# A change to a kernel

A Trainium2 kernel in raw Bass. Each change is traced through the code before it is run; then its result is given, and at the end why.

## The inputs

From the reference program:

~~~python
kernel_name = 'mk_adj_resnorm_d2_adj_r2_4769e9'
~~~

The reference program's inputs, by name, type and shape:

~~~text
x: float32 [32, 256, 128]
adj: int32 [32, 256, 256]
L0_gnn_W: float32 [128, 128]
L0_gnn_b: float32 [128]
L0_gnn_a: float32 [64, 1]
L1_gnn_W1: float32 [64, 128]
L1_gnn_b1: float32 [64]
L1_gnn_g1: float32 [64]
L1_gnn_be1: float32 [64]
L1_gnn_W2: float32 [1, 64]
L1_gnn_b2: float32 [1]
L1_gnn_Wg: float32 [128, 128]
L1_gnn_bg: float32 [128]
L1_gnn_gg: float32 [128]
L1_gnn_beg: float32 [128]
L1_gnn_Wt: float32 [128, 256]
L1_gnn_bt: float32 [128]
~~~

## The kernel

This version passes the check below. Parts that the changes do not touch are left out, as marked.

~~~python
from contextlib import ExitStack
import concourse.bass as bass
from concourse import mybir
ALU = mybir.AluOpType
ACT = mybir.ActivationFunctionType
AX = mybir.AxisListType
F32 = mybir.dt.float32
I32 = mybir.dt.int32
P = 128
EPS = 1e-5
MASKED = -float(2 ** 53)
ABS_BITS = 0x7FFFFFFF
def gnn_pair_kernel(nc, x, adj, W0, b0, a0, W1, b1, g1, be1, W2, b2, Wg, bg, gg, beg, Wt, bt, out):
    B, N, C = x.shape
    O = W1.shape[0]
    DH = a0.shape[0] // 2
    H = C // DH
    NT = N // P
    TILES = B * NT
    HALF = N // 2
    RING = N + HALF
    GI = 16
    CH = GI * HALF
    BANK = 512
    CHUNKS = N // GI
    PAIRS = CHUNKS // 2
    ND = 4
    HC = CH // 2
    KEPT_EVEN = (3, 7)
    REDONE = [k for k in range(PAIRS) if k not in KEPT_EVEN]
    KEPT = [(k, tp) for k in range(PAIRS) for tp in range(2) if tp or k in KEPT_EVEN]
    NK, NR, KB = len(KEPT), len(REDONE), 5
    ACT_ODD = (3,)
    MASK_AT = 6
    EVENS, ODDS, SQUARES = 0, B * PAIRS + 1, 2 * B * PAIRS + 1
    WIN = 2 * (PAIRS - 1)
    assert NK % KB == 0 and NR % 2 == 0
    assert N == 2 * P and C == P and 2 * O == P and CHUNKS == 16 and HC == 2 * BANK
    scratch = nc.dram_tensor("ring_scores", (B, N * HALF), F32)
    kept = nc.dram_tensor("kept_h", (B, NK, P, HC), F32)
    with ExitStack() as ctx:
# ... lines 42 to 45 left out
        def sem(name):
            return ctx.enter_context(nc.semaphore(name))
        rows = sb("rows", [P, TILES, C])
        ring = sb("ring", [P, B * RING])
        yt = sb("yt", [P, B * N])
        diff = sb("diff", [P, ND, CH])
# ... lines 52 to 54 left out
        w1t = sb("w1t", [P, O])
        w0v = sb("w0v", [P, C + H])
        wgt = sb("wgt", [P, P])
        wtt = sb("wtt", [P, 3, P])
        par = sb("par", [P, 64])
# ... lines 60 to 68 left out
        btb = sb("btb", [P, C])
# ... lines 70 to 72 left out
        pt = ring[:, 8192:8192 + NT * H * N].rearrange("p (t h n) -> p t h n", t=NT, h=H)
        xi = [diff[:, 0, q * 256:(q + 1) * 256].rearrange("p (t c) -> p t c", t=NT) for q in range(2)]
        xit = [diff[:, 0, 512 + q * 256:512 + (q + 1) * 256] for q in range(2)]
        hval = [diff[:, 0, 1024 + q * 256:1280 + q * 256].rearrange("p (t c) -> p t c", t=NT) for q in range(2)]
        sums = diff[:, 1, 0:2 * N]
        attn = diff[:, 1, 768:768 + N]
        rden = diff[:, 1, 560:560 + NT * H]
        first_of_head = diff[:, 1, 576:576 + H]
        ones = diff[:, 1, 512:544]
# ... lines 82 to 87 stand in the diff
        sring = sb("sring", [P, BANK])
        prob = sb("prob", [P, NT, N])
        probt = sb("probt", [P, NT, N])
        agg = sb("agg", [P, NT, C])
# ... lines 92 to 101 stand in the diff
        hp = ps[1][:, 0:NT * (C + H)].rearrange("p (t n) -> p t n", t=NT)
        outp = ps[1][:, 512:768]
        denp = ps[1][:, 768:1024]
        rowp = ps[1][:, 512:768]
        denr = ps[1][:, 768:768 + NT * H]
        ptp = [ps[2], ps[3]]
        hps = ps
        srp = ps[2][:, 0:BANK]
        scp = ps[2][:, BANK:2 * BANK]
        ppt = ps[3][:, 0:BANK]
        agp = ps[3][:, BANK:BANK + 256]
        yp = ps[3][:, BANK + 256:2 * BANK]
        w_loaded = sem("w_loaded")
        ident_zero = sem("ident_zero")
# ... lines 116 to 122 stand in the diff
        v_ready = sem("v_ready")
        v_copied = sem("v_copied")
        cb_ready = sem("cb_ready")
        cb_copied = sem("cb_copied")
        b0b_loaded = sem("b0b_loaded")
        xi_loaded = [sem(f"xi_loaded_{q}") for q in range(2)]
        adj_loaded = [sem(f"adj_loaded_{q}") for q in range(2)]
# ... lines 130 to 133 left out
        hp_ready = sem("hp_ready")
        hval_ready = sem("hval_ready")
        ei_read = sem("ei_read")
# ... lines 137 to 178 left out
        par_loaded = sem("par_loaded")
# ... lines 180 to 183 left out
        b_h = sem("b_h")
        b_copy = sem("b_copy")
        b_kept = sem("b_kept")
        sr_ready = sem("sr_ready")
# ... lines 188 to 205 left out
        y_copied = sem("y_copied")
# ... lines 207 to 215 left out
        xs_ready = sem("xs_ready")
        xs_ready_act = sem("xs_ready_act")
        o_ready = sem("o_ready")
        r_ready = sem("r_ready")
# ... lines 220 to 226 left out
        def ring_ap(off, dims):
            return bass.AP(ring, off, [[B * RING, P]] + dims)
        def pair_windows(b, j):
            k, tp = j // 2, j % 2
            base = b * RING + HALF * tp + 8 * k
            step = HALF // 2
            xj = ring_ap(base + 1, [[step, 2], [1, 8], [1, HALF]])
            xi_ = ring_ap(base, [[step, 2], [1, 8], [0, HALF]])
            return xj, xi_
        def odds_before(b, k):
            return b * (PAIRS - len(ACT_ODD)) + k - sum(a < k for a in ACT_ODD)
# ... lines 238 to 241 left out
        def _(sp):
            rows_in = x.rearrange("b n c -> (b n) c").rearrange("(t p) c -> p t c", p=P)
            def load_l0(b, q):
                if not isinstance(b, int) or b >= 2:
                    sp.wait_ge(xit_ready, b - 1)
                    sp.wait_ge(em_ready, 2 * b - 2)
                sp.dma_start(xi[q], x[b, :, :].rearrange("(t p) c -> p t c", p=P)).then_inc(xi_loaded[q], 16)
                sp.dma_start(adjt[:, q, :].rearrange("p (t n) -> p t n", t=NT),
                             adj[b, :, :].rearrange("(t p) n -> p t n", p=P)).then_inc(adj_loaded[q], 16)
            load_l0(0, 0)
            load_l0(1, 1)
# ... lines 253 to 258 stand in the diff
            def keep(b, i):
                sp.wait_ge(kept_copied, b * NK + i + 1)
                sp.dma_start(kept[b, i, :, :], tokeep[i % KB]).then_inc(kept_stored[i % KB], 16)
            with sp.Fori(0, B) as b:
                for i in range(NK):
                    keep(b, i)
            for q in range(KB):
                sp.wait_ge(kept_stored[q], 16 * B * NK // KB)
            sp.wait_ge(params_ready, 1)
            def load_kept(b, i, free):
                if not free:
                    ago, last = (0, i - KB) if i >= KB else (1, i - KB + NK)
                    sp.wait_ge(sr_ready, (b - ago) * PAIRS + KEPT[last][0] + 1)
                sp.dma_start(keptb[i % KB], kept[b, i, :, :]).then_inc(kept_loaded[i % KB], 16)
            def load_adj2(b, first):
                if not first:
                    sp.wait_ge(sc_masked, b)
                sp.dma_start(adjt[:, 0, :].rearrange("p (t n) -> p t n", t=NT),
                             adj[b, :, :].rearrange("(t p) n -> p t n", p=P)).then_inc(adj2_loaded, 16)
            def store_scores(b):
                sp.wait_ge(sr_copied, b + 1)
                for t in range(4):
                    sp.dma_start(scratch[b, t * (N // 4) * HALF:(t + 1) * (N // 4) * HALF].rearrange("(p n) -> p n", p=16),
                                 sring[32 * t:32 * t + 16, :]).then_inc(sr_stored, 16)
            def load_blocks(b, first):
                sp.wait_ge(sr_stored, 64 * (b + 1))
                if not first:
                    sp.wait_ge(sc_ready, b)
                else:
                    sp.wait_ge(ub_zero, 1)
                base = b * (N * HALF)
                for n, (off, width) in enumerate([(0, P - 1), (P - 1, P), (P * (HALF - 1) + N - 1, P),
                                                  (P * (HALF - 1) + P - 1, P)]):
                    dst = ub[:, n, P - width:P]
                    sp.dma_start(dst, bass.AP(scratch, base + off, [[HALF - 1, P], [1, width]])).then_inc(u_loaded, 16)
            def graph(b, lead=False, first=False):
                for k in range(PAIRS):
# ... lines 296 to 307 left out
            with sp.Fori(2, B) as b:
# ... lines 309 to 312 left out
            def store(g, q):
                sp.wait_ge(on_ready, g + 1)
                sp.wait_ge(on_ready_act, g + 1)
                sp.dma_start(out.rearrange("b n c -> (b n) c")[bass.ds(g * 4 * P, 4 * P), :].rearrange("(t p) c -> p t c", p=P),
                             onorm[q].rearrange("p (t c) -> p t c", t=4)).then_inc(out_stored[q], 16)
            with sp.Fori(0, TILES // 4 - 3, 4) as g:
                for q in range(4):
                    store(g + q, q)
            for q in range(4):
                sp.wait_ge(out_stored[q], 4 * (TILES // 4))
        @block.gpsimd
        def _(pool):
            nc.gpsimd.memset(ident[:, :], 0.0).then_inc(ident_zero, 1)
# ... lines 326 to 331 stand in the diff
                last = nc.gpsimd.affine_select(out=band[:, n, :], in_=band[:, n, :], compare_op=ALU.is_ge, fill=0.0,
                                               base=base, pattern=[[step, P]], channel_multiplier=cm)
            last.then_inc(band_ready, 1)
            nc.gpsimd.memset(ub[:, :, :], 0.0).then_inc(ub_zero, 1)
            nc.gpsimd.memset(first_of_head, 0.0).then_inc(pick_zero, 1)
            pool.wait_ge(pick_zero, 1)
            nc.gpsimd.affine_select(out=first_of_head, in_=first_of_head, compare_op=ALU.not_equal, fill=1.0, base=0,
                                    pattern=[[-DH, H]], channel_multiplier=1).then_inc(pick_ready, 1)
            def mask_blocks(b):
                pool.wait_ge(u_loaded, 64 * (b + 1))
                nc.gpsimd.tensor_tensor(ub[:, :, :], ub[:, :, :], band[:, :, :], ALU.mult).then_inc(u_masked, 1)
# ... lines 343 to 379 stand in the diff
            def exps(b, q, t, first=False):
                if t == 0:
                    act.wait_ge(bias_ready, b + 1)
                    if not first:
                        act.wait_ge(pt_ready, 2 * b - 2)
                for h in range(H):
                    c = slice(t * 1024 + h * N, t * 1024 + (h + 1) * N)
                    nc.scalar.activation(ex[q][:, c], em[q][:, c], ACT.Exp, bias=l0s[q][:, 4, t, h:h + 1])
                    last = nc.scalar.activation(em[q][:, c], em[q][:, c], ACT.Exp, scale=0.2,
                                                bias=l0s[q][:, 5, t, h:h + 1])
                last.then_inc(exp_done, 1)
            def copy_weights(b, t, first=False):
# ... lines 392 to 394 left out
                nc.scalar.activation(pt[:, :, :, t * P:(t + 1) * P],
                                     ptp[t][:, :].rearrange("p (j h n) -> p j h n", j=NT, h=H),
# ... lines 397 to 417 left out
            with act.Fori(2, B - 3, 2) as b:
# ... lines 419 to 426 left out
            def to_ring(g, q):
                act.wait_ge(ln_tr, g + 1)
                src = ps[q][:, 0:BANK].rearrange("p (b n) -> p b n", b=2)
# ... lines 430 to 432 left out
            with act.Fori(0, TILES // 4 - 1, 2) as g:
                to_ring(g, 0)
                to_ring(g + 1, 1)
            def column(n):
                return bass.AP(yt, n, [[B * N, P], [1, 1]])
            def absolute(b, j):
                act.wait_ge(sub_done, b * CHUNKS + j + 1)
                buf = diff[:, j % ND, :]
                if j % 2 == 0:
                    nc.scalar.activation(buf, buf, ACT.Abs, accum_out=column(EVENS + b * PAIRS + j // 2)).then_inc(abs_even, 1)
                else:
                    nc.scalar.activation(buf, buf, ACT.Abs).then_inc(abs_odd_act, 1)
            def keep_h(b, k, tp, first):
# ... lines 446 to 449 left out
                if tp:
                    nc.scalar.activation(tokeep[i % KB], src, ACT.Identity,
                                         accum_out=column(ODDS + b * PAIRS + k)).then_inc(kept_copied, 1)
                else:
                    nc.scalar.activation(tokeep[i % KB], src, ACT.Copy).then_inc(kept_copied, 1)
            def sum_h(b, k, tp, first=False):
# ... lines 456 to 461 left out
                nc.scalar.activation(h, h, ACT.Square, bias=par[:, 53:54],
                                     accum_out=column(SQUARES + 2 * (b * PAIRS + k) + tp)).then_inc(odd_done if tp else even_done, 1)
            def graph_sums(b, first=False):
                for k in range(PAIRS):
# ... lines 466 to 472 left out
            with act.Fori(1, B) as b:
                graph_sums(b)
            act.wait_ge(st_small, 11)
            nc.scalar.activation(par[:, 36:37], par[:, 35:36], ACT.Sqrt).then_inc(st_act, 1)
            act.wait_ge(st_small, 15)
            nc.scalar.activation(par[:, 41:42], par[:, 39:40], ACT.Abs).then_inc(st_act, 1)
# ... lines 479 to 481 left out
            def evacuate(b, k, lead=False):
                n, r = b * PAIRS + k, REDONE.index(k)
                act.wait_ge(b_h, b * NR + r + 1)
                if not (lead and k < 2):
                    act.wait_ge(sr_ready, n - 1)
                nc.scalar.activation(hcopy[:, r % 2, :], hps[r % 2][:, :], ACT.Copy)
                nc.scalar.activation(habs[:, 2 * (k % 2), :], hps[r % 2][:, :], ACT.Abs, scale=par[:, 38:39],
                                     bias=par[:, 39:40]).then_inc(b_copy, 1)
            def kept_absolutes(b, k, lead=False):
                n = b * PAIRS + k
                if not (lead and k < 2):
                    act.wait_ge(sr_ready, n - 1)
                for i, (pair_, tp) in enumerate(KEPT):
                    if pair_ == k:
                        act.wait_ge(kept_loaded[i % KB], 16 * (NK // KB) * b + 16 * (i // KB) + 16)
                        nc.scalar.activation(habs[:, 2 * (k % 2) + tp, :], keptb[i % KB], ACT.Abs, scale=par[:, 38:39],
                                             bias=par[:, 39:40]).then_inc(b_kept, 1)
            def take_scores(b, first):
                act.wait_ge(sr_ready, PAIRS * (b + 1))
# ... lines 501 to 515 left out
            def y_out(b):
                act.wait_ge(y_ready, b + 1)
                nc.scalar.activation(bass.AP(yt, b * N, [[B * N, P], [1, N]]), yp, ACT.Identity,
                                     bias=par[:, 5:6]).then_inc(y_copied, 1)
            def graph(b, lead=False, first=False, last=False):
                for k in range(PAIRS):
                    if k in REDONE:
                        evacuate(b, k, lead)
                    if k < PAIRS - 1:
# ... lines 525 to 541 left out
            with act.Fori(2, B - 1) as b:
# ... lines 543 to 546 left out
            aggt_out(B - 2)
            y_out(B - 2)
            exponentials(B - 1)
            probs_out(B - 1)
            aggt_out(B - 1)
            y_out(B - 1)
            act.wait_ge(d_small, 2)
            nc.scalar.activation(small[:, 10:11], small[:, 9:10], ACT.Sqrt).then_inc(d_sqrt, 1)
# ... lines 555 to 573 stand in the diff
            def norm_out(g, q, first=False):
                if not first:
                    act.wait_ge(out_stored[q], 4 * (g - q))
                for t in (2, 3):
                    last = nc.scalar.activation(onorm[q][:, t * C:(t + 1) * C],
                                                bass.AP(rows, (g * 4 + t) * C, [[TILES * C, P], [1, C]]), ACT.Identity,
                                                scale=bass.AP(rstd, g * 4 + t, [[TILES, P], [1, 1]]),
                                                bias=bass.AP(row_stat, (g * 4 + t) * 6, [[TILES * 6, P], [1, 1]]))
# ... lines 582 to 584 left out
            with act.Fori(4, TILES // 4 - 3, 4) as g:
# ... lines 586 to 588 left out
        def _(pe):
            pe.wait_ge(ident_done, 1)
            pe.wait_ge(w_loaded, 64)
            tw = ps[0]
            nc.tensor.transpose(tw[:, 0:P], w0raw, ident[:, :])
            nc.tensor.transpose(tw[:, P:P + O], wraw[0:O, 0, :], ident[0:O, 0:O])
            nc.tensor.transpose(tw[:, 2 * P:3 * P], wraw[:, 1, :], ident[:, :])
# ... lines 596 to 602 stand in the diff
            nc.tensor.matmul(ps[1][:, 512:512 + H], vjb[:, 0, :], ablk[:, H:2 * H], start=False, stop=True).then_inc(cb_ready, 1)
            pe.wait_ge(v_copied, 1)
            def turn_x(b, q, first=False):
                pe.wait_ge(xi_loaded[q], 8 * (b - q) + 16)
                if not first:
                    pe.wait_ge(ei_read, b)
                    pe.wait_ge(hval_ready, b)
# ... lines 610 to 612 left out
            def project_x(b, q, first=False):
                pe.wait_ge(xit_copied, b + 1)
                for t in range(NT):
                    last = nc.tensor.matmul(hp[:, t, :], xit[q][:, t * P:(t + 1) * P], w0v[:, :], start=True, stop=True)
                last.then_inc(hp_ready, 1)
                if not first:
                    pe.wait_ge(em_ready, 2 * b)
                for h in range(H):
                    last = nc.tensor.matmul(ejp[:, h, :], vjb[:, h, :], xit[q], start=True, stop=True)
                last.then_inc(ej_ready, 1)
            def transpose_weights(b, q, t, first=False):
# ... lines 624 to 626 left out
                for jt in range(NT):
                    for h in range(H):
# ... lines 629 to 632 left out
            def weighted_sums(b, q, first=False):
# ... lines 634 to 639 left out
                for dst, values in ((outp, True), (denp, False)):
                    for jt in range(NT):
                        for h in range(H):
                            w = hval[q][:, jt, h * DH:(h + 1) * DH] if values else ones
                            last = nc.tensor.matmul(dst[h * DH:(h + 1) * DH, :], w, pt[:, jt, h, :],
                                                    start=(jt == 0), stop=(jt == NT - 1))
                last.then_inc(out_ready, 1)
            def sums_to_rows(b):
# ... lines 648 to 650 left out
                for t in range(NT):
                    last = nc.tensor.matmul(denr[:, t * H:(t + 1) * H], sums[:, N + t * P:N + (t + 1) * P], first_of_head,
# ... lines 653 to 673 left out
            with pe.Fori(2, B - 3, 2) as b:
# ... lines 675 to 681 left out
            def transpose_rows(g, q, first=False):
# ... lines 683 to 685 left out
                for t in range(4):
                    last = nc.tensor.transpose(ps[q][:, t * P:(t + 1) * P], onorm[q][:, t * P:(t + 1) * P], ident[:, :])
# ... lines 688 to 690 left out
            with pe.Fori(2, TILES // 4 - 1, 2) as g:
# ... lines 692 to 694 left out
            def project(j, buf):
                for m in range(4):
                    half, bank = m % 2, m // 2
                    last = nc.tensor.matmul(hps[buf][half * O:(half + 1) * O, bank * BANK:(bank + 1) * BANK],
                                            w1t[:, :], diff[:, j % ND, m * BANK:(m + 1) * BANK], start=True, stop=True)
                return last
            def stat_chunk(b, j, first=False):
                m, k = b * PAIRS + j // 2, j // 2
# ... lines 703 to 712 left out
            nc.tensor.matmul(ps[3][:, 0:1], agg[:, 1, :], par[:, 52:53], start=True, stop=True).then_inc(shift_half, 1)
# ... lines 714 to 716 left out
            with pe.Fori(1, B) as b:
# ... lines 718 to 722 left out
            nc.tensor.matmul(ps[2][:, 0:1], diag[:, :], par[:, 48:49], start=True, stop=False)
            nc.tensor.matmul(ps[2][:, 0:1], agg[:, 1, :], par[:, 20:21], start=False, stop=True).then_inc(st_pe, 1)
            pe.wait_ge(st_small, 7)
            nc.tensor.matmul(ps[2][:, 512:514], diag[:, :], par[:, 28:30], start=True, stop=True).then_inc(st_pe, 1)
            pe.wait_ge(st_small, 18)
            nc.tensor.matmul(ps[2][:, 0:2], agg[0:O, 0, :], par[0:O, 42:44], start=True, stop=True).then_inc(st_pe, 1)
            pe.wait_ge(params_ready, 1)
            def score_products(k):
                for w in (wlin, wabs):
                    for t in range(4):
# ... lines 733 to 738 left out
                        last = nc.tensor.matmul(srp[32 * t:32 * t + 32, :], w[:, WIN - 2 * k:WIN - 2 * k + 32],
                                                src[:, (t % 2) * BANK:(t % 2 + 1) * BANK],
                                                start=(k == 0 and w is wlin), stop=(k == PAIRS - 1 and w is wabs),
                                                skip_group_check=True)
                last.then_inc(sr_ready, 1)
            def pair(b, k, lead=False):
                if k in REDONE:
                    r = REDONE.index(k)
                    pe.wait_ge(b_abs, b * NR + r + 1)
                    if not (lead and r < 2):
                        pe.wait_ge(b_copy, b * NR + r - 1)
                    project(r % 2, r % 2).then_inc(b_h, 1)
                if k or not lead:
                    pe.wait_ge(b_copy, b * NR + sum(r < k for r in REDONE))
# ... lines 753 to 755 left out
                    score_products((k - 1) % PAIRS)
            def scores(b):
# ... lines 758 to 760 left out
                for n, m in enumerate((0, 2, 1, 3)):
# ... lines 762 to 774 left out
            def aggregate(b):
                pe.wait_ge(probt_copied, b + 1)
                for t in range(NT):
                    for jt in range(NT):
                        last = nc.tensor.matmul(agp[:, t * C:(t + 1) * C], probt[:, jt, t * P:(t + 1) * P],
                                                bass.AP(rows, (NT * b + jt) * C, [[TILES * C, P], [1, C]]),
# ... lines 781 to 790 left out
            def graph(b, lead=False, first=False):
                for k in range(PAIRS):
# ... lines 793 to 806 left out
            with pe.Fori(2, B) as b:
                graph(b)
            pe.wait_ge(b_copy, B * NR)
            pe.wait_ge(b_kept, B * NK)
            score_products(PAIRS - 1)
            transpose_probs(B - 2)
            aggregate(B - 2)
            transpose_agg(B - 2)
            second_projection(B - 2)
            scores(B - 1)
            transpose_probs(B - 1)
            aggregate(B - 1)
# ... lines 819 to 852 stand in the diff
            v.tensor_copy(w0tr, tw[:, 0:P]).then_inc(w_copied, 1)
            v.tensor_copy(w1t[:, :], tw[:, P:P + O])
            v.tensor_copy(wgt[:, :], tw[:, 2 * P:3 * P])
            v.tensor_copy(wtt[:, 0, :], tw[:, 3 * P:4 * P])
            v.tensor_scalar(wtt[:, 1, :], tw[:, 4 * P:5 * P], 0.505, None, ALU.mult)
            v.tensor_scalar(wtt[:, 2, :], tw[:, 4 * P:5 * P], 0.495, None, ALU.mult)
            v.tensor_copy(w0v[:, 0:C], w0raw)
            dve.wait_ge(v_ready, 1)
            dve.wait_ge(cb_ready, 1)
            v.tensor_copy(w0v[:, C:C + H], ps[1][:, 0:H])
            v.tensor_copy(vjb, bass.AP(ps[1], H, [[2 * BANK, P], [1, H], [0, P]]))
            v.tensor_copy(biasrow[:, C:C + H], ps[1][:, 512:512 + H])
            dve.wait_ge(b0b_loaded, 16)
            v.tensor_copy(biasrow[:, 0:C], b0b).then_inc(v_copied, 1)
            dve.wait_ge(v_copied, 1)
            def bcast(ap, dims):
                return bass.AP(ap.tensor, ap.offset, [list(ap.ap[0])] + dims)
# ... lines 870 to 873 left out
            def masked_ej(b, q, first=False):
# ... lines 875 to 877 left out
                if not first:
                    dve.wait_ge(pmax_done, 2 * b - 2)
                for t in range(NT):
                    v.tensor_tensor(em[q][:, t * 1024:(t + 1) * 1024].rearrange("p (h n) -> p h n", h=H), ejp,
                                    bcast(mneg[:, t * N:(t + 1) * N], [[0, H], [1, N]]), ALU.add).then_inc(em_ready, 1)
            def values(b, q, first=False):
                dve.wait_ge(hp_ready, b + 1)
# ... lines 885 to 890 stand in the diff
                v.tensor_tensor(ex[q][:, c], ex[q][:, c], em[q][:, c], ALU.max).then_inc(pmax_done, 1)
            def maxima(b, q, first=False):
                k = l0s[q]
                for t in range(NT):
# ... lines 895 to 903 stand in the diff
                dve.wait_ge(l0_small, 4 * b + 1)
                v.scalar_tensor_tensor(out=k[:, 3], in0=k[:, 2], scalar=0.2, in1=k[:, 2], op0=ALU.mult,
                                       op1=ALU.max).then_inc(l0_small, 1)
                dve.wait_ge(l0_small, 4 * b + 2)
                v.tensor_tensor(k[:, 6], k[:, 2], k[:, 3], ALU.subtract).then_inc(l0_small, 1)
                v.scalar_tensor_tensor(out=k[:, 7], in0=k[:, 2], scalar=0.2, in1=k[:, 3], op0=ALU.mult,
                                       op1=ALU.subtract).then_inc(l0_small, 1)
# ... lines 911 to 914 left out
                v.scalar_tensor_tensor(out=k[:, 5], in0=k[:, 1], scalar=-0.2, in1=k[:, 7], op0=ALU.mult,
                                       op1=ALU.add).then_inc(bias_ready, 1)
            def add_rows(b):
# ... lines 918 to 920 left out
                v.tensor_tensor(attn.rearrange("p (h d) -> p h d", d=DH), rowp.rearrange("p (h d) -> p h d", d=DH),
                                bcast(rden, [[1, NT * H], [0, DH]]), ALU.mult).then_inc(attn_ready, 1)
                dve.wait_ge(attn_ready, b + 1)
                both = bass.AP(rows, NT * C * b, [[TILES * C, P], [1, NT * C]])
                v.tensor_tensor(both, both, attn, ALU.add).then_inc(row_ready, 1)
            def row_statistics(b):
                dve.wait_ge(row_ready, b + 1)
                for t in range(NT):
                    v.bn_stats(bass.AP(row_stat, (NT * b + t) * 6, [[TILES * 6, P], [1, 6]]),
                               bass.AP(rows, (NT * b + t) * C, [[TILES * C, P], [1, C]])).then_inc(row_stats, 1)
            def attend(b, q, start=False, end=False):
                if not (start and b == 0):
                    weights(b - 1, 1 - q, 1)
                if not start:
                    add_rows(b - 2)
                if not end:
                    mask(b + 1, 1 - q)
                    masked_ej(b + 1, 1 - q, start and b == 0)
# ... lines 939 to 951 stand in the diff
            with dve.Fori(2, B - 3, 2) as b:
                attend(b, 0)
                attend(b + 1, 1)
            attend(B - 2, 0)
            attend(B - 1, 1, end=True)
            weights(B - 1, 1, 1)
            for b in (B - 2, B - 1):
                add_rows(b)
                row_statistics(b)
            def row_moments(base, done, ready):
                me, mo = row_stat[:, :, 1], row_stat[:, :, 4]
                ve, vo = row_stat[:, :, 2], row_stat[:, :, 5]
                v.tensor_tensor(mu[:, :], me, mo, ALU.add).then_inc(done, 1)
                v.tensor_tensor(rstd[:, :], ve, vo, ALU.add).then_inc(done, 1)
                v.tensor_tensor(me, me, mo, ALU.subtract).then_inc(done, 1)
                dve.wait_ge(done, base + 3)
                v.tensor_tensor(me, me, me, ALU.mult).then_inc(done, 1)
                v.tensor_scalar(rstd[:, :], rstd[:, :], 1.0 / C, EPS, ALU.mult, ALU.add).then_inc(done, 1)
                v.tensor_scalar(mu[:, :], mu[:, :], 0.5, None, ALU.mult).then_inc(done, 1)
                dve.wait_ge(done, base + 6)
                v.scalar_tensor_tensor(out=rstd[:, :], in0=me, scalar=0.25, in1=rstd[:, :], op0=ALU.mult,
                                       op1=ALU.add).then_inc(ready, 1)
# ... lines 974 to 978 left out
            def norm_rows(g, q, first=False):
                if not first:
                    dve.wait_ge(ln_tr, g - 1)
                for t in range(4):
                    last = v.tensor_scalar(onorm[q][:, t * C:(t + 1) * C], bass.AP(rows, (g * 4 + t) * C, [[TILES * C, P], [1, C]]),
                                           bass.AP(mu, g * 4 + t, [[TILES, P], [1, 1]]),
                                           bass.AP(rstd, g * 4 + t, [[TILES, P], [1, 1]]), ALU.subtract, ALU.mult)
                last.then_inc(ln_row, 1)
                dve.wait_ge(ln_row, g + 1)
                v.tensor_scalar(bass.AP(rows, g * 4 * C, [[TILES * C, P], [1, 4 * C]]), onorm[q], 1.0, None,
# ... lines 989 to 991 left out
            with dve.Fori(2, TILES // 4 - 1, 2) as g:
# ... lines 993 to 997 left out
            def subtract(b, j):
                xj, xi_ = pair_windows(b, j)
                v.tensor_tensor(chunk4(diff[:, j % ND, :]), xj, xi_, ALU.subtract).then_inc(sub_done, 1)
            def subtract_half(j):
                off = j * (B // 2) * RING
                v.tensor_tensor(diff[:, j % ND, :].rearrange("p (g i) -> p g i", i=HALF),
                                ring_ap(off + HALF, [[RING, B // 2], [1, HALF]]),
                                ring_ap(off, [[RING, B // 2], [1, HALF]]), ALU.subtract).then_inc(sub_done, 1)
            def absolute_odd(b, j):
                dve.wait_ge(sub_done, b * CHUNKS + j + 1)
                bits = diff[:, j % ND, :].bitcast(I32)
                v.tensor_scalar(bits, bits, ABS_BITS, None, ALU.bitwise_and).then_inc(abs_odd, 1)
            half_stat = prob[:, 0, 0:24].rearrange("p (n s) -> p n s", s=6)
            def half_statistics(j):
                dve.wait_ge(h_ready, B * CHUNKS + j + 1)
                for bank in range(2):
                    last = v.bn_stats(half_stat[:, 2 * j + bank, :], hps[j][:, bank * BANK:(bank + 1) * BANK])
                last.then_inc(half_done, 1)
            def graph_stats(b, first=False, last=False):
                for k in range(PAIRS):
# ... lines 1018 to 1028 left out
            for half in range(2):
                v.tensor_copy(agg[:, 1, half * O:(half + 1) * O], w1t[:, :])
# ... lines 1031 to 1034 left out
            v.tensor_scalar(par[:, 52:53], yt[:, EVENS:EVENS + 1], -1.0 / CH, None, ALU.mult).then_inc(shift_sum, 1)
            dve.wait_ge(shift_half, 1)
            v.tensor_copy(par[:, 53:54], ps[3][:, 0:1]).then_inc(shift_ready, 1)
            graph_stats(0, first=True)
            with dve.Fori(1, B - 1) as b:
# ... lines 1040 to 1044 left out
            dve.wait_ge(odd_done, B * PAIRS)
            dve.wait_ge(even_done, B * PAIRS)
            col = [par[:, i:i + 1] for i in range(64)]
# ... lines 1048 to 1053 left out
            v.tensor_reduce(col[20], yt[:, EVENS:EVENS + B * PAIRS], AX.X, ALU.add)
            v.tensor_reduce(col[48], yt[:, ODDS:ODDS + B * PAIRS], AX.X, ALU.add)
            v.tensor_reduce(col[49], yt[:, SQUARES:SQUARES + 2 * B * PAIRS], AX.X, ALU.add).then_inc(done, 1)
            for half in range(2):
                v.tensor_copy(diag[0:O, half * O:(half + 1) * O], ident[0:O, 0:O])
                v.tensor_copy(diag[O:P, half * O:(half + 1) * O], ident[O:P, O:P])
            v.bn_aggr(par[:, 22:24], prob[:, 0, 0:24])
# ... lines 1061 to 1066 left out
            v.tensor_tensor(col[25], col[24], col[53], ALU.add)
# ... lines 1068 to 1073 left out
            v.scalar_tensor_tensor(out=col[30], in0=col[25], scalar=-0.5 * pairs, in1=col[49], op0=ALU.mult, op1=ALU.add)
            v.tensor_tensor(col[31], col[27], col[23], ALU.add).then_inc(done, 1)
            at(6)
            v.scalar_tensor_tensor(out=col[28], in0=col[31], scalar=-n128, in1=col[30], op0=ALU.mult,
                                   op1=ALU.add).then_inc(done, 1)
            dve.wait_ge(st_pe, 2)
            v.tensor_tensor(col[32], col[24], col[24], ALU.mult)
            v.scalar_tensor_tensor(out=col[33], in0=col[24], scalar=-float(B * N), in1=ps[2][:, 513:514], op0=ALU.mult,
                                   op1=ALU.add).then_inc(done, 1)
            at(8)
            v.tensor_scalar(col[33], col[33], 1.0 / NF, None, ALU.mult)
            v.tensor_scalar(col[34], ps[2][:, 512:513], 2.0 / NF, EPS, ALU.mult, ALU.add).then_inc(done, 1)
            at(9)
            v.scalar_tensor_tensor(out=col[34], in0=col[32], scalar=float(B * N) / NF, in1=col[34], op0=ALU.mult,
                                   op1=ALU.add)
            v.tensor_tensor(col[21], col[33], col[33], ALU.mult)
            v.tensor_tensor(col[37], col[33], col[24], ALU.add).then_inc(done, 1)
            at(10)
            v.tensor_tensor(col[35], col[34], col[21], ALU.subtract).then_inc(done, 1)
            dve.wait_ge(par_loaded, 16 * 13)
            v.tensor_tensor(col[37], col[37], col[0], ALU.add)
# ... lines 1095 to 1102 left out
            v.tensor_tensor(col[39], col[40], col[2], ALU.add).then_inc(done, 1)
            v.tensor_scalar(col[44], col[3], 0.505, None, ALU.mult)
            v.tensor_scalar(col[45], col[3], 0.495, None, ALU.mult)
            v.tensor_copy(agg[0:O, 0, :], bass.AP(par, 3, [[64, O], [0, P]])).then_inc(done, 1)
            at(16)
            dve.wait_ge(wz_ready, 2)
            v.tensor_tensor(wlin[0:O, WIN:WIN + 1], col[44][0:O], col[38][0:O], ALU.mult)
            v.tensor_tensor(wlin[O:P, WIN + 1:WIN + 2], col[44][O:P], col[38][O:P], ALU.mult)
            v.tensor_copy(wabs[0:O, WIN:WIN + 1], col[45][0:O])
            v.tensor_copy(wabs[O:P, WIN + 1:WIN + 2], col[45][O:P])
# ... lines 1113 to 1116 left out
            v.tensor_tensor(col[46], ps[2][:, 0:1], col[4], ALU.add)
# ... lines 1118 to 1121 left out
            def differences(b, r):
                xj, xi_ = pair_windows(b, 2 * REDONE[r])
                v.tensor_tensor(chunk4(diff[:, r % 2, :]), xj, xi_, ALU.subtract).then_inc(b_sub, 1)
            def absolutes(b, r):
                dve.wait_ge(b_sub, b * NR + r + 1)
                bits = diff[:, r % 2, :].bitcast(I32)
# ... lines 1128 to 1132 left out
            def masked(b):
# ... lines 1134 to 1136 left out
                v.scalar_tensor_tensor(out=prob[:, :, :].rearrange("p t n -> p (t n)"), in0=scp, scalar=col[46], in1=mneg,
                                       op0=ALU.add, op1=ALU.add).then_inc(sc_masked, 1)
# ... lines 1139 to 1142 left out
            def normalise_agg(b):
# ... lines 1144 to 1147 left out
                for t in range(NT):
                    last = v.tensor_scalar(agg[:, t, :], agp[:, t * C:(t + 1) * C], small[:, 6 + t:7 + t], None, ALU.mult)
                last.then_inc(agg_copied, 1)
            def y_statistics(b):
                dve.wait_ge(y_copied, b + 1)
                v.bn_stats(bass.AP(row_stat, b * 6, [[TILES * 6, P], [1, 6]]),
                           bass.AP(yt, b * N, [[B * N, P], [1, N]])).then_inc(y_stats, 1)
                both = bass.AP(rows, NT * C * b, [[TILES * C, P], [C, NT], [1, C]])
                v.tensor_tensor(both, both, bass.AP(btb, 0, [[C, P], [0, NT], [1, C]]), ALU.add).then_inc(bt_added, 1)
            def graph_scores(b, lead=False, first=False, last=False):
                for k in range(PAIRS):
                    if k in REDONE:
                        r = REDONE.index(k)
                        dve.wait_ge(b_h, b * NR + r + 1)
                        if r < NR - 2:
                            differences(b, r + 2)
                            absolutes(b, r + 2)
                        elif not last:
                            differences(b + 1, r + 2 - NR)
                            absolutes(b + 1, r + 2 - NR)
# ... lines 1168 to 1181 left out
            with dve.Fori(2, B - 1) as b:
# ... lines 1183 to 1193 left out
            v.tensor_scalar(small[:, 9:10], small[:, 17:18], EPS, None, ALU.add).then_inc(d_small, 1)
# ... lines 1195 to 1197 left out
            v.tensor_tensor(small[:, 12:13], small[:, 11:12], par[:, 6:7], ALU.mult).then_inc(d_small, 1)
            dve.wait_ge(d_small, 4)
            v.tensor_tensor(small[:, 14:15], small[:, 16:17], small[:, 12:13], ALU.mult).then_inc(d_small, 1)
            dve.wait_ge(d_small, 5)
            v.tensor_tensor(small[:, 13:14], par[:, 7:8], small[:, 14:15], ALU.subtract).then_inc(d_par, 1)
            dve.wait_ge(bt_added, B)
            def residual(g, q):
# ... lines 1205 to 1218 stand in the diff
            v.reciprocal(rstd[:, :], rstd[:, :]).then_inc(d_lnready, 1)
            dve.wait_ge(d_lnready, 1)
            v.scalar_tensor_tensor(out=row_stat[:, :, 0], in0=mu[:, :], scalar=-1.0, in1=rstd[:, :], op0=ALU.mult,
                                   op1=ALU.mult).then_inc(d_lnready, 1)
            def norm_out(g, q, first=False):
                if not first:
                    dve.wait_ge(out_stored[q], 4 * (g - q))
                for t in range(2):
                    last = v.tensor_scalar(onorm[q][:, t * C:(t + 1) * C], bass.AP(rows, (g * 4 + t) * C, [[TILES * C, P], [1, C]]),
                                           bass.AP(mu, g * 4 + t, [[TILES, P], [1, 1]]),
                                           bass.AP(rstd, g * 4 + t, [[TILES, P], [1, 1]]), ALU.subtract, ALU.mult)
# ... lines 1230 to 1232 left out
            with dve.Fori(4, TILES // 4 - 3, 4) as g:
# ... lines 1234 to 1253 left out
~~~

## The check

Each version is built for the chip and then run in the instruction-level simulator with its race detector on. The run must end, and the outputs must be finite and agree with the reference within bounds. A version can fail by a data race, a semaphore race, a deadlock, NaN or inf, wrong values, a read of memory that it has not written, or a refusal by the build. The simulator fills memory that was never written with NaN and refuses most reads of bytes that still belong to an earlier tile. The race detector takes semaphore waits and drains, with what follows from them, as order. Queue order serves between TensorE's matmuls and transposes, except in the row-tile case below; on another engine it does not order a compute instruction's write after an earlier compute instruction's read, whatever the distance. It also counts as data races, when nothing orders them, two engines on one PSUM bank and 32-partition quadrant, reads included; two matmuls from different row tiles of one tiling mode into one bank and quadrant; and two Pool instructions in which different Q7 cores both read or both write the same 16 partitions, the cores being counted from each operand's start partition. A wait on an engine's compute instruction covers its earlier compute instructions. Most reads of SBUF or PSUM bytes last written under another tensor's name are refused, padding included.

## Change 1, to the kernel above

~~~diff
--- before.py
+++ after.py
@@ -82,6 +82,8 @@
         vjb = diff[:, 2, 0:H * P].rearrange("p (h n) -> p h n", h=H)
         w0raw, w0tr = diff[:, 2, 512:640], diff[:, 2, 640:768]
         ablk, b0col, b0b = diff[:, 2, 768:776], diff[:, 2, 776:777], diff[:, 2, 896:1024]
+        acols = diff[:, 2, 778:780]
+        head = diff[:, 2, 784:784 + H]
         biasrow = diff[:, 2, 1024:1024 + C + H]
         wraw = diff[:, 3, 0:512].rearrange("p (k n) -> p k n", k=4)
         l0s = [diff[:, 3, 512 + q * 64:576 + q * 64].rearrange("p (k t h) -> p k t h", k=8, t=NT) for q in range(2)]
@@ -92,10 +94,8 @@
         aggt = sb("aggt", [P, N])
         tokeep = [hcopy[:, q, :] for q in range(4)] + [habs[:, 0, :]]
         keptb = [diff[:, 2 + q // 2, q % 2 * HC:(q % 2 + 1) * HC] for q in range(4)] + [hcopy[:, 2, :]]
-        ys = [diff[:, q, 0:512] for q in range(2)]
-        yz = [diff[:, q, 512:1024] for q in range(2)]
-        xs = [diff[:, q, 1024:1536] for q in range(2)]
-        onorm = [diff[:, 2 + q % 2, q // 2 * 512:(q // 2 + 1) * 512] for q in range(4)]
+        slots = [diff[:, i // 4, i % 4 * BANK:(i % 4 + 1) * BANK] for i in range(16)]
+        yabs, yz, xs, onorm = slots[0:4], slots[4:8], slots[8:12], slots[12:16]
         ps = [pb(f"ps{i}", [P, 2 * BANK]) for i in range(4)]
         ejp = ps[0][:, :].rearrange("p (h n) -> p h n", h=H)
         xtp = ps[1][:, 0:256]
@@ -116,7 +116,9 @@
         ident_done = sem("ident_done")
         ones_ready = sem("ones_ready")
         rows_loaded = sem("rows_loaded")
-        ablk_zero = sem("ablk_zero")
+        head_one = sem("head_one")
+        head_ready = sem("head_ready")
+        ablk_ready = sem("ablk_ready")
         a_loaded = sem("a_loaded")
         wt_ready = sem("wt_ready")
         w_copied = sem("w_copied")
@@ -253,6 +255,16 @@
             for g in range(4):
                 part = slice(g * TILES // 4, (g + 1) * TILES // 4)
                 sp.dma_start(rows[:, part, :], rows_in[:, part, :]).then_inc(rows_loaded, 16)
+            sp.dma_start(btb[:, :], bt.rearrange("(a n) -> a n", a=1).to_broadcast([P, C])).then_inc(par_loaded, 16)
+            for col, v in enumerate([b1, g1, be1]):
+                for half in range(2):
+                    sp.dma_start(par[half * O:(half + 1) * O, col:col + 1],
+                                  v.rearrange("(n a) -> n a", a=1)).then_inc(par_loaded, 16)
+            for half in range(2):
+                sp.dma_start(par[half * O:(half + 1) * O, 3:4], W2.rearrange("a n -> n a")).then_inc(par_loaded, 16)
+            sp.dma_start(par[:, 4:5], b2.rearrange("(a n) -> a n", a=1).to_broadcast([P, 1])).then_inc(par_loaded, 16)
+            for col, v in ((5, bg), (6, gg), (7, beg)):
+                sp.dma_start(par[:, col:col + 1], v.rearrange("(n a) -> n a", a=1)).then_inc(par_loaded, 16)
             with sp.Fori(2, B - 1, 2) as b:
                 load_l0(b, 0)
                 load_l0(b + 1, 1)
@@ -326,6 +338,12 @@
             pool.wait_ge(ident_zero, 1)
             nc.gpsimd.affine_select(out=ident[:, :], in_=ident[:, :], compare_op=ALU.not_equal, fill=1.0, base=0,
                                     pattern=[[-1, P]], channel_multiplier=1).then_inc(ident_done, 1)
+            nc.gpsimd.memset(head, 1.0).then_inc(head_one, 1)
+            pool.wait_ge(head_one, 1)
+            nc.gpsimd.affine_select(out=head, in_=head, compare_op=ALU.is_ge, fill=0.0, base=0, pattern=[[-DH, H]],
+                                    channel_multiplier=1)
+            nc.gpsimd.affine_select(out=head, in_=head, compare_op=ALU.is_ge, fill=0.0, base=DH - 1, pattern=[[DH, H]],
+                                    channel_multiplier=-1).then_inc(head_ready, 1)
             nc.gpsimd.memset(band[:, :, :], 1.0).then_inc(band_one, 1)
             pool.wait_ge(band_one, 1)
             for n, (base, cm, step) in enumerate([(-1, -1, 1), (0, 1, -1), (-1, 1, -1), (-1, -1, 1)]):
@@ -343,37 +361,27 @@
             with pool.Fori(0, B) as b:
                 mask_blocks(b)
             def x_part(g, q):
-                if not isinstance(g, int) or g >= 2:
-                    pool.wait_ge(o_ready, g - 1)
+                if not isinstance(g, int):
+                    pool.wait_ge(o_ready, g - 3)
                 nc.gpsimd.tensor_copy(xs[q].rearrange("p (b n) -> p b n", b=2),
                                       ring_ap(g * 2 * RING, [[RING, 2], [1, N]])).then_inc(xs_ready, 2)
-            pool.wait_ge(y_copied, B)
-            pool.wait_ge(b_h, B * NR)
+            pool.wait_ge(sr_ready, B * PAIRS)
             x_part(0, 0)
-            with pool.Fori(2, TILES // 4 - 1, 2) as g:
+            x_part(2, 2)
+            with pool.Fori(4, TILES // 4 - 3, 4) as g:
                 x_part(g, 0)
+                x_part(g + 2, 2)
         @block.scalar
         def _(act):
             act.dma_start(w0raw, W0).then_inc(w_loaded, 16)
             act.dma_start(wraw[0:O, 0, :], W1).then_inc(w_loaded, 16)
             act.dma_start(wraw[:, 1, :], Wg).then_inc(w_loaded, 16)
             act.dma_start(wraw[:, 2:4, :], Wt.rearrange("o (k c) -> o k c", k=2)).then_inc(w_loaded, 16)
-            act.wait_ge(ablk_zero, 1)
-            for h in range(H):
-                act.dma_start(ablk[DH * h:DH * (h + 1), h:h + 1], a0[0:DH, :]).then_inc(a_loaded, 16)
-                act.dma_start(ablk[DH * h:DH * (h + 1), H + h:H + h + 1], a0[DH:2 * DH, :]).then_inc(a_loaded, 16)
+            for k in range(2):
+                act.dma_start(acols[:, k:k + 1],
+                              bass.AP(a0.tensor, a0.offset + k * DH, [[0, H], [1, DH], [1, 1]])).then_inc(a_loaded, 16)
             act.dma_start(b0col, b0.rearrange("(n a) -> n a", a=1)).then_inc(a_loaded, 16)
             act.dma_start(b0b, b0.rearrange("(a n) -> a n", a=1).to_broadcast([P, C])).then_inc(b0b_loaded, 16)
-            act.dma_start(btb[:, :], bt.rearrange("(a n) -> a n", a=1).to_broadcast([P, C])).then_inc(par_loaded, 16)
-            for col, v in enumerate([b1, g1, be1]):
-                for half in range(2):
-                    act.dma_start(par[half * O:(half + 1) * O, col:col + 1],
-                                  v.rearrange("(n a) -> n a", a=1)).then_inc(par_loaded, 16)
-            for half in range(2):
-                act.dma_start(par[half * O:(half + 1) * O, 3:4], W2.rearrange("a n -> n a")).then_inc(par_loaded, 16)
-            act.dma_start(par[:, 4:5], b2.rearrange("(a n) -> a n", a=1).to_broadcast([P, 1])).then_inc(par_loaded, 16)
-            for col, v in ((5, bg), (6, gg), (7, beg)):
-                act.dma_start(par[:, col:col + 1], v.rearrange("(n a) -> n a", a=1)).then_inc(par_loaded, 16)
             def transposed_x(b, q):
                 act.wait_ge(xit_ready, b + 1)
                 nc.scalar.activation(xit[q], xtp, ACT.Copy).then_inc(xit_copied, 1)
@@ -555,19 +563,19 @@
             act.wait_ge(d_par, 1)
             def norm_y(g, q, first=False):
                 if not first:
-                    act.wait_ge(o_ready, g - 1)
-                for dst, func in ((yz, ACT.Identity), (ys, ACT.Abs)):
+                    act.wait_ge(o_ready, g - 3)
+                for dst, func in ((yz, ACT.Identity), (yabs, ACT.Abs)):
                     last = nc.scalar.activation(dst[q], bass.AP(yt, g * BANK, [[B * N, P], [1, BANK]]), func,
                                                 scale=small[:, 12:13], bias=small[:, 13:14])
                 last.then_inc(ys_z, 1)
-                if q == 1:
+                if q % 2:
                     nc.scalar.activation(xs[q].rearrange("p (b n) -> p b n", b=2),
                                          ring_ap(g * 2 * RING, [[RING, 2], [1, N]]), ACT.Copy).then_inc(xs_ready_act, 2)
-            norm_y(0, 0, True)
-            norm_y(1, 1, True)
-            with act.Fori(2, TILES // 4 - 1, 2) as g:
-                norm_y(g, 0)
-                norm_y(g + 1, 1)
+            for q in range(4):
+                norm_y(q, q, True)
+            with act.Fori(4, TILES // 4 - 3, 4) as g:
+                for q in range(4):
+                    norm_y(g + q, q)
             act.wait_ge(d_lnsq, 1)
             nc.scalar.activation(rstd[:, :], rstd[:, :], ACT.Sqrt).then_inc(d_lnsq, 1)
             act.wait_ge(d_lnready, 2)
@@ -596,7 +604,7 @@
             nc.tensor.transpose(tw[:, 3 * P:4 * P], wraw[:, 2, :], ident[:, :])
             nc.tensor.transpose(tw[:, 4 * P:5 * P], wraw[:, 3, :], ident[:, :]).then_inc(wt_ready, 1)
             pe.wait_ge(w_copied, 1)
-            pe.wait_ge(a_loaded, 16 * (2 * H + 1))
+            pe.wait_ge(ablk_ready, 1)
             nc.tensor.matmul(ps[1][:, 0:2 * H], w0tr, ablk, start=True, stop=True).then_inc(v_ready, 1)
             pe.wait_ge(cb_copied, 1)
             nc.tensor.matmul(ps[1][:, 512:512 + H], vjb[:, 0, :], ablk[:, 0:H], start=True, stop=False)
@@ -819,34 +827,34 @@
             transpose_agg(B - 1)
             second_projection(B - 1)
             def output(g, q, first=False):
-                if q == 0:
-                    pe.wait_ge(xs_ready, g + 1)
-                else:
-                    pe.wait_ge(xs_ready_act, g)
+                pe.wait_ge(xs_ready_act if q % 2 else xs_ready, g + 1)
                 pe.wait_ge(ys_z, g + 1)
                 if not first:
-                    pe.wait_ge(r_ready, g - 1)
+                    pe.wait_ge(r_ready, g - 3)
                 for t in range(4):
                     nc.tensor.matmul(ps[q][:, t * C:(t + 1) * C], xs[q][:, t * P:(t + 1) * P], wtt[:, 0, :],
                                      start=True, stop=False)
                     nc.tensor.matmul(ps[q][:, t * C:(t + 1) * C], yz[q][:, t * P:(t + 1) * P], wtt[:, 1, :],
                                      start=False, stop=False)
-                    last = nc.tensor.matmul(ps[q][:, t * C:(t + 1) * C], ys[q][:, t * P:(t + 1) * P], wtt[:, 2, :],
+                    last = nc.tensor.matmul(ps[q][:, t * C:(t + 1) * C], yabs[q][:, t * P:(t + 1) * P], wtt[:, 2, :],
                                             start=False, stop=True)
                 last.then_inc(o_ready, 1)
-            output(0, 0, True)
-            output(1, 1, True)
-            with pe.Fori(2, TILES // 4 - 1, 2) as g:
-                output(g, 0)
-                output(g + 1, 1)
+            for q in range(4):
+                output(q, q, True)
+            with pe.Fori(4, TILES // 4 - 3, 4) as g:
+                for q in range(4):
+                    output(g + q, q)
         @block.vector
         def _(dve):
             v = nc.vector
-            v.memset(ablk, 0.0).then_inc(ablk_zero, 1)
             v.memset(ones, 1.0).then_inc(ones_ready, 1)
             v.memset(wlin[:, :], 0.0).then_inc(wz_ready, 1)
             v.memset(wabs[:, :], 0.0).then_inc(wz_ready, 1)
-            dve.wait_ge(a_loaded, 16 * (2 * H + 1))
+            dve.wait_ge(a_loaded, 48)
+            dve.wait_ge(head_ready, 1)
+            for k in range(2):
+                last = v.tensor_scalar(ablk[:, k * H:(k + 1) * H], head, acols[:, k:k + 1], None, ALU.mult)
+            last.then_inc(ablk_ready, 1)
             v.tensor_copy(vjb[:, 0, :], bass.AP(b0col.tensor, b0col.offset, [list(b0col.ap[0]), [0, P]])).then_inc(cb_copied, 1)
             dve.wait_ge(wt_ready, 1)
             tw = ps[0]
@@ -885,6 +893,9 @@
                 if not first:
                     dve.wait_ge(out_ready, b - 1)
                 v.tensor_tensor(hval[q], hp[:, :, 0:C], bcast(biasrow, [[0, NT], [1, C]]), ALU.add).then_inc(hval_ready, 1)
+                k = l0s[q]
+                v.tensor_tensor(k[:, 0], hp[:, :, C:C + H], bcast(biasrow[:, C:C + H], [[0, NT], [1, H]]),
+                                ALU.add).then_inc(ei_read, 1)
             def weights(b, q, t):
                 dve.wait_ge(exp_done, 2 * b + t + 1)
                 c = slice(t * 1024, (t + 1) * 1024)
@@ -895,9 +906,8 @@
                     dve.wait_ge(em_ready, 2 * b + t + 1)
                     v.tensor_reduce(k[:, 1, t, :], em[q][:, t * 1024:(t + 1) * 1024].rearrange("p (h n) -> p h n", h=H),
                                     AX.X, ALU.max).then_inc(mj_ready, 1)
-                dve.wait_ge(hp_ready, b + 1)
-                v.tensor_tensor(k[:, 0], hp[:, :, C:C + H], bcast(biasrow[:, C:C + H], [[0, NT], [1, H]]),
-                                ALU.add).then_inc(ei_read, 1)
+                    if t == 0:
+                        values(b, q, first)
                 dve.wait_ge(mj_ready, 2 * b + 2)
                 dve.wait_ge(ei_read, b + 1)
                 v.tensor_tensor(k[:, 2], k[:, 0], k[:, 1], ALU.add).then_inc(l0_small, 1)
@@ -939,13 +949,11 @@
                 weights(b, q, 0)
                 if not end:
                     maxima(b + 1, 1 - q, start and b == 0)
-                    values(b + 1, 1 - q, start and b == 0)
                 if not start:
                     row_statistics(b - 2)
             mask(0, 0)
             masked_ej(0, 0, True)
             maxima(0, 0, True)
-            values(0, 0, True)
             attend(0, 0, start=True)
             attend(1, 1, start=True)
             dve.wait_ge(rows_loaded, 64)
@@ -1205,14 +1213,18 @@
                 dve.wait_ge(o_ready, g + 1)
                 dst = bass.AP(rows, g * 4 * C, [[TILES * C, P], [1, 4 * C]])
                 v.tensor_tensor(dst, ps[q][:, 0:BANK], dst, ALU.add).then_inc(r_ready, 1)
+            def output_statistics(g):
                 dve.wait_ge(r_ready, g + 1)
                 for t in range(4):
                     last = v.bn_stats(bass.AP(row_stat, (4 * g + t) * 6, [[TILES * 6, P], [1, 6]]),
                                       bass.AP(rows, (4 * g + t) * C, [[TILES * C, P], [1, C]]))
                 last.then_inc(o_stats, 1)
-            with dve.Fori(0, TILES // 4 - 1, 2) as g:
-                residual(g, 0)
-                residual(g + 1, 1)
+            with dve.Fori(0, TILES // 4 - 3, 4) as g:
+                for q in (0, 2):
+                    residual(g + q, q)
+                    residual(g + q + 1, q + 1)
+                    output_statistics(g + q)
+                    output_statistics(g + q + 1)
             dve.wait_ge(o_stats, TILES // 4)
             row_moments(6, ln_small, d_lnsq)
             dve.wait_ge(d_lnsq, 2)
~~~

### Trace

1. The diff, hunk by hunk.
 - Views: `acols` at `diff[:, 2, 778:780]`, `head` at `diff[:, 2, 784:784+H]`.
 - `slots`: 16 blocks of 512; `yabs`, `yz`, `xs`, `onorm` fill `diff` rows 0, 1, 2, 3.
 - Semaphores: `ablk_zero` goes; `head_one`, `head_ready`, `ablk_ready` come.
 - SP takes the 13 `par_loaded` DMAs from ACT.
 - Pool builds `head` with a memset and two `affine_select`; `x_part` uses slots 0 and 2.
 - ACT loads `acols` with two DMAs; `norm_y` runs four deep.
 - PE waits `ablk_ready`; `output` uses `ps[0..3]`.
 - DVE builds `ablk`; `values` moves into `maxima` and takes the `ei_read` op; `residual` is split from `output_statistics`.

2. Views. `em` uses `t * 1024` with `h * N` and N = 256, so H = 4 and DH = 32. `ablk` is 768:776, `b0col` 776, `acols` 778:780, `head` 784:788, `b0b` 896:1024. They are disjoint, and all are one tensor, `diff`. CH = 2048 holds four blocks of 512.

3. Does early use of `onorm` hit layer-0 data? `norm_rows` now writes `diff[3, 0:512]` (old `wraw`) and 512:1024 (old `l0s`, 512:640). PE's reads of `wraw` end with `wt_ready`, which DVE waits on. ACT's last reads of `l0s` precede `exp_done`, waited on in `weights(B - 1, 1, 1)`. DVE's own reads in `maxima` lie behind `bias_ready`, which ACT waits on before that `exp_done`. Closed.

4. `par_loaded`: 1 + 6 + 2 + 1 + 3 = 13 DMAs, and DVE waits `16 * 13`, the full total. SP reaches them without a wait on anything later. Closed.

5. `ablk`. `a_loaded` gets two `acols` DMAs and `b0col`: 48, the value waited on. For column h the first select keeps p >= 32h and the second p <= 32h + 31, so `head` is the right mask; multiplied by `acols` it gives the old block layout. `ablk_ready` follows the second `tensor_scalar`, and PE waits for it before reading `ablk`. The scalar is a [P, 1] fp32 operand, legal on VectorE. The `acols` source has dims 4 × 32 × 1 against a [128, 1] destination: 128 elements each, in the same order. Whether the builder wants equal ranks is not shown.

6. Pool's order while building `head`. The memset increments `head_one`, and `pool.wait_ge(head_one, 1)` comes before the first `affine_select`. That select writes `head` and carries no increment. The next instruction, `nc.gpsimd.affine_select(out=head, in_=head, ... base=DH - 1 ...)`, reads and rewrites the same 4 columns on all 128 partitions. Is there a wait or a drain between them? None: `head_ready` is incremented only by the second.

7. Could something else order that pair? Queue order serves between TensorE's matmuls and transposes, not between compute instructions on another engine, and Pool is not TensorE. The older `band` loop also issues selects back to back, but each works on its own `band[:, n, :]`, so no select there reads another's output. `ident`, `band` and `first_of_head` each wait between memset and select. The Trainium skill's GPSIMD page says that consecutive Pool instructions are not a barrier between Q7 cores, and that a core starts its next share when its own share is done. Both selects start at partition 0, so each core reads only what it wrote itself; the silicon hazard of different cores does not arise. The check nevertheless counts waits and drains as order, and this read after a write has neither. The finding stands: an unordered access pair on `head`, on every schedule.

8. `values` inside `maxima`. For b = 1 and above it waits `hp_ready`, then `out_ready >= b - 1` unless `first`. PE increments `hp_ready` before `ej_ready` in `project_x`, and the `em` reduced earlier already needs `ej`. New is that `bias_ready` of b now comes after `out_ready` of b - 2. That closes a cycle only if ACT issues `exps(b)` ahead of `copy_weights(b - 2)`. `exps(b)` itself waits `pt_ready >= 2b - 2`, which follows DVE's `weights(b - 2)` work. ACT's loop order is in left-out lines, so no cycle is shown. `turn_x` waits both `ei_read` and `hval_ready`, and both still come once per graph.

9. Output counts. `x_part(0, 0)` takes `xs_ready` to 2 and `x_part(2, 2)` to 4; `output(0)` waits 1 and `output(2)` waits 3. Odd groups: `xs_ready_act` is 2 then 4, waited at 2 and 4. At g = 4 the Pool waits `o_ready >= 1`, so `output(0)` has left `xs[0]`; `x_part(6, 2)` waits 3, covering `output(2)`. `norm_y(4)` waits `o_ready >= 1`, and `output(4)` waits `r_ready >= 1`, so DVE has read `ps[0]`. A middle trip, g = 8, waits 5 on each, covering group 4. The last four groups follow the same rule, and the existing `store` loop has the same bound.

10. Bytes under the first output writes. Pool waits `sr_ready >= B * PAIRS`; the last `score_products` follows `b_copy` and `b_kept`, so the `keptb` readers in `diff[2]` are done. ACT's `norm_y` follows `d_par`, which lies behind the last graph's `y_copied`, so `diff[0]` and `diff[1]` are free. `output(2)` and `output(3)` write `ps[2]` and `ps[3]` after `ys_z` of 3 and 4, hence after the last reads of `scp` and `yp`. Closed.

11. `residual(g + q)` and `residual(g + q + 1)` precede their statistics; each statistics call waits `r_ready >= g + 1` for its group. `o_stats` still ends at `TILES // 4`. Final `norm_out` writes `diff[3]`, apart from `xs`, `yz` and `yabs`. Closed.

12. Weighing. The buffer rotation, counters and moved DMAs trace clean. The shape of the `acols` DMA and ACT's hidden loop order remain minor doubts. The certain defect is the second `affine_select` reading `head` straight after the first wrote it, with no wait on Pool. It is met at the start of every run, so a data race is the forecast; the remaining doubt is whether the detector counts one core's own sequence as ordered.

Verdict before the run: it fails with a data race (chance of passing: 30 in 100).

### Result

The version failed with a data race.

~~~text
RaceCondition: Single-core race (core 0)
READ(diff) without proper synchronization with prior op WRITE(diff) which is Pool instruction #9, but this READ is only synchronized with Pool instructions through #8.
Prior Instruction I-479 :  PL TensorScalarAffineSelect wait:S[head_one]>=1 out=[dt.float32@diff_set+4880:[[8192, 128], [1, 4]]] in=[R[Pool_zero], dt.float32@diff_set+4880:[[8192, 128], [1, 4]]] base=0 pattern=[[-32, 4]] channel_multiplier=1 compare_op=AluOpType.is_ge fill_value=nan 
Current Instruction I-480 :  PL TensorScalarAffineSelect out=[dt.float32@diff_set+4880:[[8192, 128], [1, 4]]] in=[R[Pool_zero], dt.float32@diff_set+4880:[[8192, 128], [1, 4]]] base=31 pattern=[[32, 4]] channel_multiplier=-1 compare_op=AluOpType.is_ge fill_value=nan  update:S[head_ready]++1
~~~

## Trying a fix

Steps 6 and 7 found this fault: I-480's read of `head` at +4880 follows I-479's write, Pool instruction #9, while Pool is synchronized only through #8. The first select needs an increment, and Pool a wait on it before the second; `head_one` can serve for both.

~~~diff
--- before.py
+++ after.py
@@ -342,5 +342,6 @@
             pool.wait_ge(head_one, 1)
             nc.gpsimd.affine_select(out=head, in_=head, compare_op=ALU.is_ge, fill=0.0, base=0, pattern=[[-DH, H]],
-                                    channel_multiplier=1)
+                                    channel_multiplier=1).then_inc(head_one, 1)
+            pool.wait_ge(head_one, 2)
             nc.gpsimd.affine_select(out=head, in_=head, compare_op=ALU.is_ge, fill=0.0, base=DH - 1, pattern=[[DH, H]],
                                     channel_multiplier=-1).then_inc(head_ready, 1)
~~~

The memset takes `head_one` to 1 and the first select, issued behind the wait for 1, takes it to 2. The second select then reads and rewrites `head` in order. The new increment is ordered after the wait that did not count it, so no semaphore race follows. What remains is a hidden second fault, chiefly the earlier `out_ready` wait in `values` against the left-out ACT loop order; that seems the smaller likelihood. Chance of passing: 82 in 100.

The patched version passed the check.

The run confirms that the one increment and the wait for 2 on `head_one` are enough for the whole check, including the four-deep rotation and the moved `values`. It was not run on a chip. The patch cures the fault by ordering the pair and keeps every part of the change. The printed code shows no other place to mend.

## Why change 1 failed

The rule comes from the check as given: semaphore waits and drains, with what follows from them, make order, and queue order serves between TensorE's matmuls and transposes, except in the row-tile case, but not between compute instructions on another engine. Pool's queue therefore does not order a read after its own earlier write. Before the change there was no `head`: DVE zeroed `ablk`, and ACT waited `ablk_zero` before its DMAs filled the columns, with PE waiting on `a_loaded`.

On a chip, the Trainium skill's GPSIMD page describes stale reads where a different core wrote the partitions. Both selects cover the same 128 partitions from the same start, so each core rereads its own share. Whether the missing wait does harm there is unclear; it was not run.

The trace in hindsight. The forecast of a data race was right. Steps 6 and 7 decided it. The closing doubt of step 12, whether one core's own sequence counts as ordered, is settled for this checker: it does not. The doubt in step 5 about the rank of the `acols` source is settled by the patched version, which leaves that DMA alone and passed; so is the doubt in step 8 about ACT's order, which rested on left-out lines. Step 10 also rested partly on left-out lines for the order before `d_par`.

To carry over. When instructions on one engine other than TensorE rewrite the same bytes in place one after another, check that each is ordered after the previous one by a semaphore wait, a drain or what follows from them. A wait on the initial memset alone covers the memset's write, not the rewrites issued after it.
